# A change to a kernel

A Trainium2 kernel in Tile for eight cores. Each change is traced through the code before it is run; then its result is given, and at the end why.

## The inputs

From the reference program:

~~~python
kernel_name = 'mk_xattn_ffn_d1_seqx_r4_f3a2e8'
~~~

The reference program's inputs, by name, type and shape, before any split over the cores:

~~~text
x: bfloat16 [8, 256, 256]
ctx_1024: bfloat16 [8, 256, 256]
mask_Bx1x1xS2_fk0: bfloat16 [8, 1, 1, 256]
L0_xattn_Wq: bfloat16 [256, 256]
L0_xattn_bq: bfloat16 [256]
L0_xattn_Wk: bfloat16 [256, 256]
L0_xattn_bk: bfloat16 [256]
L0_xattn_Wv: bfloat16 [256, 256]
L0_xattn_bv: bfloat16 [256]
L0_xattn_Wo: bfloat16 [256, 256]
L0_xattn_bo: bfloat16 [256]
L0_ffn_w_gate: bfloat16 [256, 8]
L0_ffn_c_fc: bfloat16 [8, 256, 768]
L0_ffn_c_proj: bfloat16 [8, 384, 256]
~~~

## The kernel

This version passes the check below.

~~~python
import numpy as np
import concourse.bass as bass
import concourse.tile as tile
from concourse import mybir
F32 = mybir.dt.float32
BF16 = mybir.dt.bfloat16
AF = mybir.ActivationFunctionType
OP = mybir.AluOpType
AX = mybir.AxisListType
SHARD = ("core_a", "core_b", "hbm")
GROUPS = [list(range(8))]
H, DH, D, S, E, FF = 16, 16, 256, 256, 8, 384
CAP = 1024.0
def input_shard_spec():
    return {
        "x": (SHARD, None, None),
        "ctx_1024": (SHARD, None, None),
        "mask_Bx1x1xS2_fk0": (SHARD, None, None, None),
    }
def kernel(tc, ins, outs):
    nc = tc.nc
    out = outs[0]
    x_d = ins["x"][0].rearrange("(t p) d -> p t d", p=128)
    c_d = ins["ctx_1024"][0].rearrange("(t p) d -> p t d", p=128)
    m_d = ins["mask_Bx1x1xS2_fk0"][0, 0]
    ET = mybir.EngineType
    with (
        tc.sbuf_pool(name="w", bufs=1) as wp,
        tc.sbuf_pool(name="s", bufs=1) as sp,
        tc.sbuf_pool(name="r", bufs=3) as rp,
        tc.psum_pool(name="big", bufs=2) as pb,
        tc.psum_pool(name="ps", bufs=3) as ps,
        tc.manual_schedule(engines={ET.PE, ET.Activation, ET.DVE, ET.Pool}),
    ):
        x_sb = sp.tile([128, 2, D], BF16, name="x_sb")
        nc.sync.dma_start(out=x_sb[:], in_=x_d)
        c_sb = sp.tile([128, 2, D], BF16, name="c_sb")
        nc.scalar.dma_start(out=c_sb[:], in_=c_d)
        W = {}
        def loadw(n):
            t = wp.tile([128, 2, D], BF16, name=n)
            nc.sync.dma_start(out=t[:], in_=ins["L0_xattn_" + n].rearrange("(k p) n -> p k n", p=128))
            W[n] = t
        def loadb(n):
            t = wp.tile([128, 2], BF16, name=n)
            nc.sync.dma_start(out=t[:], in_=ins["L0_xattn_" + n].rearrange("(k p) -> p k", p=128))
            W[n] = t
        def loadr(n):
            t = wp.tile([128, D], BF16, name=n)
            nc.sync.dma_start(out=t[:], in_=ins["L0_xattn_" + n].rearrange("(o n) -> o n", o=1).broadcast_to([128, D]))
            W[n] = t
        loadw("Wk")
        loadw("Wq")
        loadb("bk")
        loadb("bq")
        mkb = wp.tile([128, 2], BF16, name="mkb")
        nc.sync.dma_start(out=mkb[:], in_=m_d.rearrange("o (k p) -> p (o k)", p=128))
        loadw("Wv")
        loadr("bv")
        wo = wp.tile([128, 2, D], BF16, name="wo")
        for m in range(2):
            nc.sync.dma_start(out=wo[64 * m : 64 * m + 64], in_=ins["L0_xattn_Wo"][128 * m : 128 * m + 128, :].rearrange("(g q) n -> q g n", g=2))
        W["bo"] = wp.tile([1, D], BF16, name="bo")
        nc.sync.dma_start(out=W["bo"][:], in_=ins["L0_xattn_bo"].rearrange("(o n) -> o n", o=1))
        wg = wp.tile([128, 2, E], BF16, name="wg")
        nc.sync.dma_start(out=wg[:], in_=ins["L0_ffn_w_gate"].rearrange("(k p) n -> p k n", p=128))
        fc, pj = [], []
        for e in range(E):
            t = wp.tile([128, 2, 2 * FF], BF16, name=f"fc{e}")
            nc.sync.dma_start(out=t[:], in_=ins["L0_ffn_c_fc"][e].rearrange("(k p) n -> p k n", p=128))
            fc.append(t)
            t = wp.tile([128, 3, D], BF16, name=f"pj{e}")
            nc.sync.dma_start(out=t[:], in_=ins["L0_ffn_c_proj"][e].rearrange("(k p) n -> p k n", p=128))
            pj.append(t)
        ones = wp.tile([128, 256], BF16, name="ones")
        nc.vector.memset(ones[:], 1.0)
        scr = {}
        def pace(n, cols=256):
            if "t" not in scr:
                scr["t"] = ps.tile([128, 256], F32, name="scr", tag="scr", bufs=1)
            for _ in range(n):
                nc.tensor.matmul(scr["t"][:, 0:cols], ones[:, 0:128], ones[:, 0:cols])
        pace(22, 128)
        warm = sp.tile([128, 1], F32, name="warm")
        nc.vector.memset(warm[:], 0.0)
        nc.scalar.activation(warm[:], warm[:], AF.Exp)
        ident = wp.tile([128, 128], BF16, name="ident")
        nc.gpsimd.memset(ident[:], 0.0)
        nc.gpsimd.affine_select(out=ident[:], in_=ident[:], compare_op=OP.not_equal, fill=1.0, base=0,
                                pattern=[[-1, 128]], channel_multiplier=1)
        mhalf = wp.tile([128, 1], F32, name="mhalf")
        nc.gpsimd.memset(mhalf[:], -0.5)
        eo = wp.tile([128, 2], F32, name="eo_sb")
        nc.vector.memset(eo[:, 0:1], 0.0)
        for r in range(4):
            nc.vector.memset(eo[32 * r : 32 * r + 16, 0:1], 1.0)
        nc.vector.tensor_scalar(eo[:, 1:2], eo[:, 0:1], -1.0, 1.0, OP.mult, OP.add)
        ebase = wp.tile([128, E], F32, name="ebase")
        nc.vector.memset(ebase[:], float(np.e))
        va = sp.tile([128, 2, H, DH + 1], BF16, name="va")
        nc.vector.memset(va[:], 1.0)
        def ln_stats(src):
            st = rp.tile([128, nc.vector.BN_STATS_DIM], F32, name="st", tag="st", bufs=4)
            mv = rp.tile([128, 2], F32, name="mv", tag="mv", bufs=4)
            rs = rp.tile([128, 1], F32, name="rs", tag="rs", bufs=4)
            nc.vector.bn_stats(st[:], src)
            nc.vector.bn_aggr(mv[:], st[:])
            nc.vector.tensor_scalar(rs[:], mv[:, 1:2], 1e-5, None, OP.add)
            nc.gpsimd.tensor_tensor(rs[:], rs[:], mhalf[:], OP.pow)
            return mv, rs
        def ln_apply(dst, src, mv, rs):
            nc.vector.tensor_scalar(dst, src, mv[:, 0:1], rs[:], OP.subtract, OP.mult)
        def transp(src, scratch=False):
            scr.pop("t", None) if scratch else None
            tp = ps.tile([128, 2, 128], BF16, name="tp", **(dict(tag="scr", bufs=1) if scratch else dict(tag="sm")))
            for k in range(2):
                nc.tensor.transpose(tp[:, k, :], src[:, k * 128 : (k + 1) * 128], ident[:])
            return tp
        mv0, rs0 = ln_stats(x_sb[:, 0, :])
        cT_ps = [pb.tile([128, 2048], BF16, name=f"cT_ps{k}", tag="big") for k in range(2)]
        cT = sp.tile([128, 2, S], BF16, name="cT")
        for k in range(2):
            for t in range(2):
                nc.tensor.transpose(cT_ps[k][:, t * 128 : (t + 1) * 128], c_sb[:, t, k * 128 : (k + 1) * 128], ident[:])
        nc.scalar.copy(cT[:, 0, :], cT_ps[0][:, 0:S])
        st1 = rp.tile([128, nc.vector.BN_STATS_DIM], F32, name="st", tag="st", bufs=4)
        nc.vector.bn_stats(st1[:], x_sb[:, 1, :])
        nc.vector.tensor_copy(cT[:, 1, :], cT_ps[1][:, 0:S])
        pace(3, 128)
        mv1 = rp.tile([128, 2], F32, name="mv", tag="mv", bufs=4)
        rs1 = rp.tile([128, 1], F32, name="rs", tag="rs", bufs=4)
        xn = sp.tile([128, 2, D], BF16, name="xn")
        ln_apply(xn[:, 0, :], x_sb[:, 0, :], mv0, rs0)
        k_ps = [ps.tile([128, S], F32, name=f"k_ps{m}", tag="sm") for m in range(2)]
        kz = [sp.tile([128, 2, S], BF16, name=f"kz{i}") for i in range(2)]
        bkz = sp.tile([128, 2, 2], F32, name="bkz")
        bqf = sp.tile([128, 2], F32, name="bqf")
        mk = sp.tile([128, 2], F32, name="mk")
        nc.gpsimd.tensor_tensor(bkz[:], eo[:].unsqueeze(2).broadcast_to([128, 2, 2]),
                                W["bk"][:].unsqueeze(1).broadcast_to([128, 2, 2]), OP.mult)
        nc.gpsimd.tensor_copy(bqf[:], W["bq"][:])
        def kevac(i, c, m, eng):
            cs = slice(c * 128, (c + 1) * 128)
            if eng is nc.scalar:
                nc.scalar.activation(kz[i][:, m, cs], k_ps[m][:, cs], AF.Identity, scale=eo[:, i : i + 1], bias=bkz[:, i, m : m + 1])
            else:
                nc.vector.tensor_scalar(kz[i][:, m, cs], k_ps[m][:, cs], eo[:, i : i + 1], bkz[:, i, m : m + 1], OP.mult, OP.add)
        xnT = [sp.tile([128, 2, 128], BF16, name=f"xnT{t}") for t in range(2)]
        qT = [sp.tile([128, 2, 128], BF16, name=f"qT{t}") for t in range(2)]
        def qproj(t, engs, first=False):
            for m in range(2):
                if first and m == 1:
                    q_ps = pb.tile([128, 2, 512], F32, name="q_ps", tag="big")[:, 0, 0:128]
                else:
                    q_ps = ps.tile([128, 128], F32, name="q_ps", tag="sm")[:]
                for k in range(2):
                    nc.tensor.matmul(q_ps, W["Wq"][:, k, m * 128 : (m + 1) * 128], xnT[t][:, k, :], start=(k == 0), stop=(k == 1))
                if engs[m] is nc.scalar:
                    nc.scalar.activation(qT[t][:, m, :], q_ps, AF.Identity, bias=bqf[:, m : m + 1])
                else:
                    nc.vector.tensor_scalar(qT[t][:, m, :], q_ps, bqf[:, m : m + 1], None, OP.add)
        for k in range(2):
            for m in range(2):
                nc.tensor.matmul(k_ps[m][:], W["Wk"][:, k, m * 128 : (m + 1) * 128], cT[:, k, :], start=(k == 0), stop=(k == 1))
        tp = transp(xn[:, 0, :], True)
        kevac(0, 0, 0, nc.vector)
        kevac(0, 0, 1, nc.scalar)
        nc.vector.tensor_copy(xnT[0][:], tp[:])
        kevac(1, 0, 1, nc.scalar)
        kevac(1, 0, 0, nc.vector)
        nc.vector.bn_aggr(mv1[:], st1[:])
        nc.vector.tensor_scalar(rs1[:], mv1[:, 1:2], 1e-5, None, OP.add)
        nc.gpsimd.tensor_tensor(rs1[:], rs1[:], mhalf[:], OP.pow)
        nc.gpsimd.tensor_scalar(mk[:], mkb[:], -1e9, None, OP.mult)
        qproj(0, (nc.vector, nc.scalar), True)
        pace(3)
        pt = {}
        def logits(t, g, k):
            lg = pb.tile([128, 2, 4, 128], F32, name="lg", tag="big")
            for j in range(4):
                for rr in range(2):
                    r = 2 * g + rr
                    m, pr = j // 2, j % 2
                    sl = slice(32 * r, 32 * r + 32)
                    nc.tensor.matmul(lg[:, rr, j, :], kz[pr][sl, m, k * 128 : (k + 1) * 128], qT[t][sl, m, :], tile_position=(32 * r, 0))
            p = rp.tile([128, 2, 4, 128], BF16, name="p", tag="p", bufs=5)
            nc.scalar.activation(p[:], lg[:], AF.Exp, bias=mk[:, k : k + 1], scale=0.25)
            pt[(t, g, k)] = p
        v_ps = {}
        def vproj(t):
            v_ps[t] = ps.tile([128, D], F32, name="v_ps", tag="sm")
            for k in range(2):
                nc.tensor.matmul(v_ps[t][:], cT[:, k, t * 128 : (t + 1) * 128], W["Wv"][:, k, :], start=(k == 0), stop=(k == 1))
        def vevac(t):
            nc.vector.tensor_tensor(va[:, t, :, 0:DH], v_ps[t][:].rearrange("p (h d) -> p h d", h=H),
                                    W["bv"][:].rearrange("p (h d) -> p h d", h=H), OP.add)
        o_t, rc, at, w_t = {}, {}, {}, {}
        x2 = [sp.tile([128, D], F32, name=f"x2_{t}") for t in range(2)]
        x2n = [sp.tile([128, D], BF16, name=f"x2n{t}") for t in range(2)]
        hT = [sp.tile([128, 2, 128], BF16, name=f"hT{t}") for t in range(2)]
        atT = [sp.tile([128, 2, 128], BF16, name=f"atT{t}") for t in range(2)]
        ok = [sp.tile([128, H], BF16, name=f"ok{t}") for t in range(2)]
        wt = [sp.tile([128, E], F32, name=f"wt{t}") for t in range(2)]
        sel = [sp.tile([128, E], BF16, name=f"sel{t}") for t in range(2)]
        def av(t, g, k):
            if k == 0:
                o_t[(t, g)] = ps.tile([128, 8, DH + 1], F32, name="o_ps", tag="sm")
            if g == 0 and k == 0:
                rc[t] = sp.tile([128, H, 1], F32, name=f"rc{t}")
                at[t] = sp.tile([128, H, DH], BF16, name=f"at{t}")
            for rr in range(2):
                for j in range(4):
                    m, pr = j // 2, j % 2
                    h = 8 * m + 2 * (2 * g + rr) + pr
                    nc.tensor.matmul(o_t[(t, g)][:, 4 * m + 2 * rr + pr, :], pt[(t, g, k)][:, rr, j, :], va[:, k, h, :],
                                     start=(k == 0 and rr == 0 and j == 0), stop=(k == 1 and rr == 1 and j == 3))
        def norm(t, g):
            hs_ = slice(8 * g, 8 * g + 8)
            o_ps = o_t[(t, g)]
            nc.vector.reciprocal(rc[t][:, hs_, :], o_ps[:, :, DH : DH + 1])
            nc.vector.tensor_tensor(at[t][:, hs_, :], o_ps[:, :, 0:DH], rc[t][:, hs_, :].broadcast_to([128, 8, DH]), OP.mult)
        def at_transp_pe(t, g):
            tpa[(t, g)] = ps.tile([128, 128], BF16, name="tpa", tag="sm")
            nc.tensor.transpose(tpa[(t, g)][:], at[t][:, 8 * g : 8 * g + 8, :].rearrange("p h d -> p (h d)"), ident[:])
        def at_evac(t, g):
            nc.vector.tensor_copy(atT[t][:, g, :], tpa[(t, g)][:])
        def at_transp(t, g):
            at_transp_pe(t, g)
            at_evac(t, g)
        tpa = {}
        def resid(t):
            w_t[t] = ps.tile([128, D], F32, name="w_ps", tag="sm")
            nc.tensor.matmul(w_t[t][:], ident[:], x_sb[:, t, :], start=True, stop=False)
            nc.tensor.matmul(w_t[t][:], ones[0:1, 0:128], W["bo"][:], start=False, stop=False)
        def oproj(t, g):
            nc.tensor.matmul(w_t[t][:], atT[t][:, g, :], wo[:, g, :], start=False, stop=(g == 1))
        def okay(t):
            okt = sp.tile([128, H], F32, name=f"okt{t}")
            rcf = rc[t][:].rearrange("p h o -> p (h o)")
            nc.gpsimd.tensor_scalar(okt[:], rcf, 1e-30, None, OP.is_ge)
            nc.gpsimd.tensor_scalar(rcf, rcf, 1e30, None, OP.is_le)
            nc.gpsimd.tensor_tensor(ok[t][:], okt[:], rcf, OP.mult)
        gx = {}
        def gate_pe(t):
            g_ps = ps.tile([128, E], F32, name="g_ps", tag="sm")
            for k in range(2):
                nc.tensor.matmul(g_ps[:], hT[t][:, k, :], wg[:, k, :], start=(k == 0), stop=(k == 1))
            gl = sp.tile([128, E], F32, name=f"gl{t}")
            nc.scalar.copy(gl[:], g_ps[:])
            gx[t] = gl
        def gate1(t):
            gl = gx[t]
            top = sp.tile([128, 8], F32, name=f"top{t}")
            ex = sp.tile([128, E], F32, name=f"ex{t}")
            nc.vector.max(top[:], gl[:])
            nc.gpsimd.tensor_scalar(ex[:], gl[:], top[:, 0:1], None, OP.subtract)
            nc.gpsimd.tensor_tensor(ex[:], ebase[:], ex[:], OP.pow)
            nc.gpsimd.tensor_scalar(sel[t][:], gl[:], top[:, 1:2], None, OP.is_ge)
            gx[t] = ex
        sms = [sp.tile([128, 1], F32, name=f"sm{t}") for t in range(2)]
        def gate2(t, i):
            ex = gx[t]
            if i == 0:
                nc.vector.reduce_sum(sms[t][:], ex[:], axis=AX.X)
            elif i == 1:
                nc.vector.reciprocal(sms[t][:], sms[t][:])
            else:
                nc.vector.scalar_tensor_tensor(wt[t][:], ex[:], sms[t][:], sel[t][:], OP.mult, OP.mult)
        hps, hs, acc = {}, {}, {}
        def up(t, e):
            hp = pb.tile([128, 2, 512], F32, name="hp", tag="big")
            for j in range(6):
                o_ = hp[:, j // 3, (j % 3) * 128 : (j % 3 + 1) * 128]
                for k in range(2):
                    nc.tensor.matmul(o_, fc[e][:, k, j * 128 : (j + 1) * 128], hT[t][:, k, :], start=(k == 0), stop=(k == 1))
            sl = rp.tile([128, 384], BF16, name="sl", tag="sl", bufs=3)
            nc.scalar.activation(sl[:], hp[:, 0, 0:384], AF.Silu)
            hps[(t, e)] = (hp, sl)
        def glu(t, e):
            hp, sl = hps.pop((t, e))
            hh = rp.tile([128, 384], BF16, name="hh", tag="hh", bufs=7)
            nc.vector.tensor_tensor(hh[:], hp[:, 1, 0:384], sl[:], OP.mult)
            hs[(t, e)] = hh
        res = [sp.tile([128, D], BF16, name=f"res{t}") for t in range(2)]
        every = [sp.tile([128, 8, D], BF16, name=f"every{t}") for t in range(2)]
        yps = {}
        def down_pe(t, e):
            hh = hs[(t, e)]
            yp = ps.tile([128, D], F32, name="yp", tag="sm")
            for j in range(3):
                nc.tensor.matmul(yp[:], hh[:, j * 128 : (j + 1) * 128], pj[e][:, j, :], start=(j == 0), stop=(j == 2))
            yps[(t, e)] = yp
        def accum(t, e):
            src = acc.get(t, x2[t])
            dst = res[t] if e == E - 1 else rp.tile([128, D], F32, name="acc", tag="acc", bufs=3)
            nc.vector.scalar_tensor_tensor(dst[:], yps[(t, e)][:], wt[t][:, e : e + 1], src[:], OP.mult, OP.add)
            acc[t] = dst
        def down(t, e):
            down_pe(t, e)
            accum(t, e)
        def send(t, pieces):
            n = 128 // pieces
            sls = [slice(i * n, (i + 1) * n) for i in range(pieces)]
            with tc.collective(replica_groups=GROUPS, shared_outs=[every[t][:]], sems=pieces) as cc:
                incs = [cc.remote_dma_broadcast_einops(every[t][s_], res[t][s_], remote_sem=r_, repeat="R p f -> S p R f")
                        for s_, r_ in zip(sls, cc.sems)]
                for s_, r_, i_ in zip(sls, cc.sems, incs):
                    cc.wait_inc(r_, i_, acquire=[every[t][s_]])
            for s_ in sls:
                nc.sync.dma_start(out=out.rearrange("r (t p) d -> p t r d", p=128)[s_, t], in_=every[t][s_])
        logits(0, 0, 0)
        kevac(0, 1, 1, nc.vector)
        kevac(0, 1, 0, nc.vector)
        kevac(1, 1, 0, nc.vector)
        kevac(1, 1, 1, nc.vector)
        ln_apply(xn[:, 1, :], x_sb[:, 1, :], mv1, rs1)
        logits(0, 0, 1)
        tp = transp(xn[:, 1, :])
        vproj(0)
        vproj(1)
        nc.vector.tensor_copy(xnT[1][:], tp[:])
        vevac(0)
        logits(0, 1, 0)
        vevac(1)
        qproj(1, (nc.vector, nc.vector))
        pace(1)
        logits(0, 1, 1)
        av(0, 0, 0)
        av(0, 0, 1)
        norm(0, 0)
        pace(2)
        logits(1, 0, 0)
        av(0, 1, 0)
        pace(2)
        av(0, 1, 1)
        norm(0, 1)
        at_transp(0, 0)
        logits(1, 0, 1)
        resid(0)
        at_transp(0, 1)
        oproj(0, 0)
        logits(1, 1, 0)
        oproj(0, 1)
        av(1, 0, 0)
        pace(3)
        mv, rs = ln_stats(w_t[0][:])
        nc.vector.tensor_copy(x2[0][:], w_t[0][:])
        okay(0)
        logits(1, 1, 1)
        pace(2)
        av(1, 0, 1)
        pace(4)
        norm(1, 0)
        ln_apply(x2n[0][:], x2[0][:], mv, rs)
        tp = transp(x2n[0][:])
        pace(1)
        nc.vector.tensor_copy(hT[0][:], tp[:])
        up(0, 0)
        av(1, 1, 0)
        av(1, 1, 1)
        norm(1, 1)
        gate_pe(0)
        at_transp_pe(1, 0)
        up(0, 1)
        at_evac(1, 0)
        gate1(0)
        glu(0, 0)
        at_transp_pe(1, 1)
        resid(1)
        up(0, 2)
        at_evac(1, 1)
        glu(0, 1)
        oproj(1, 0)
        oproj(1, 1)
        nc.scalar.copy(x2[1][:], w_t[1][:])
        down_pe(0, 0)
        up(0, 3)
        gate2(0, 0)
        glu(0, 2)
        gate2(0, 1)
        mv, rs = ln_stats(w_t[1][:])
        gate2(0, 2)
        nc.gpsimd.tensor_scalar(x2n[1][:], x2[1][:], mv[:, 0:1], rs[:], OP.subtract, OP.mult)
        okay(1)
        down_pe(0, 1)
        up(0, 4)
        glu(0, 3)
        accum(0, 0)
        accum(0, 1)
        units = [(t, e) for t in range(2) for e in range(E)]
        for i in range(5, 2 * E):
            down(*units[i - 3])
            if i - 3 == E - 1:
                send(0, 1)
            up(*units[i])
            if i == 6:
                gate_pe(1)
            glu(*units[i - 1])
            if i == 6:
                gate1(1)
            if i in (8, 9, 10):
                gate2(1, i - 8)
            if i == 5:
                tp = transp(x2n[1][:])
                nc.scalar.copy(hT[1][:], tp[:])
        down(*units[-3])
        down_pe(*units[-2])
        glu(*units[-1])
        accum(*units[-2])
        down(*units[-1])
        send(1, 2)
~~~

## The check

Each version is built for the chip and then run in the instruction-level simulator with its race detector on. The run must end, and the outputs must be finite and agree with the reference within bounds. A version can fail by a data race, a semaphore race, a deadlock, NaN or inf, wrong values, a read of memory that it has not written, or a refusal by the build. The simulator fills memory that was never written with NaN and refuses most reads of bytes that still belong to an earlier tile. Tile gives a tile its slot at its first write; tiles of one tag take their slots in the order in which the code first writes them, while other ready work may be reordered; a deadlock over slots is found when the kernel is built. The race detector takes semaphore waits and drains, with what follows from them, as order. Queue order serves between TensorE's matmuls and transposes, except in the row-tile case below; on another engine it does not order a compute instruction's write after an earlier compute instruction's read, whatever the distance. It also counts as data races, when nothing orders them, two engines on one PSUM bank and 32-partition quadrant, reads included; two matmuls from different row tiles of one tiling mode into one bank and quadrant; and two Pool instructions in which different Q7 cores both read or both write the same 16 partitions, the cores being counted from each operand's start partition. A wait on an engine's compute instruction covers its earlier compute instructions. Most reads of SBUF or PSUM bytes last written under another tensor's name are refused, padding included.

## Change 1, to the kernel above

~~~diff
--- before.py
+++ after.py
@@ -11,6 +11,8 @@
 GROUPS = [list(range(8))]
 H, DH, D, S, E, FF = 16, 16, 256, 256, 8, 384
 CAP = 1024.0
+OKW = 2048.0
+ALL_OK = 256 * (H * OKW + 2)
 def input_shard_spec():
     return {
         "x": (SHARD, None, None),
@@ -23,6 +25,7 @@
     x_d = ins["x"][0].rearrange("(t p) d -> p t d", p=128)
     c_d = ins["ctx_1024"][0].rearrange("(t p) d -> p t d", p=128)
     m_d = ins["mask_Bx1x1xS2_fk0"][0, 0]
+    low_d = nc.inline_tensor(np.tril(np.ones((8, 8), np.float32), -1), name="low")
     ET = mybir.EngineType
     with (
         tc.sbuf_pool(name="w", bufs=1) as wp,
@@ -199,9 +202,9 @@
         x2n = [sp.tile([128, D], BF16, name=f"x2n{t}") for t in range(2)]
         hT = [sp.tile([128, 2, 128], BF16, name=f"hT{t}") for t in range(2)]
         atT = [sp.tile([128, 2, 128], BF16, name=f"atT{t}") for t in range(2)]
-        ok = [sp.tile([128, H], BF16, name=f"ok{t}") for t in range(2)]
+        selok = [sp.tile([128, E + H], BF16, name=f"selok{t}") for t in range(2)]
+        sel = [selok[t][:, 0:E] for t in range(2)]
         wt = [sp.tile([128, E], F32, name=f"wt{t}") for t in range(2)]
-        sel = [sp.tile([128, E], BF16, name=f"sel{t}") for t in range(2)]
         def av(t, g, k):
             if k == 0:
                 o_t[(t, g)] = ps.tile([128, 8, DH + 1], F32, name="o_ps", tag="sm")
@@ -237,9 +240,9 @@
         def okay(t):
             okt = sp.tile([128, H], F32, name=f"okt{t}")
             rcf = rc[t][:].rearrange("p h o -> p (h o)")
-            nc.gpsimd.tensor_scalar(okt[:], rcf, 1e-30, None, OP.is_ge)
+            nc.gpsimd.tensor_scalar(okt[:], rcf, 1e-30, OKW, OP.is_ge, OP.mult)
             nc.gpsimd.tensor_scalar(rcf, rcf, 1e30, None, OP.is_le)
-            nc.gpsimd.tensor_tensor(ok[t][:], okt[:], rcf, OP.mult)
+            nc.gpsimd.tensor_tensor(selok[t][:, E : E + H], okt[:], rcf, OP.mult)
         gx = {}
         def gate_pe(t):
             g_ps = ps.tile([128, E], F32, name="g_ps", tag="sm")
@@ -255,7 +258,7 @@
             nc.vector.max(top[:], gl[:])
             nc.gpsimd.tensor_scalar(ex[:], gl[:], top[:, 0:1], None, OP.subtract)
             nc.gpsimd.tensor_tensor(ex[:], ebase[:], ex[:], OP.pow)
-            nc.gpsimd.tensor_scalar(sel[t][:], gl[:], top[:, 1:2], None, OP.is_ge)
+            nc.gpsimd.tensor_scalar(sel[t], gl[:], top[:, 1:2], None, OP.is_ge)
             gx[t] = ex
         sms = [sp.tile([128, 1], F32, name=f"sm{t}") for t in range(2)]
         def gate2(t, i):
@@ -265,7 +268,7 @@
             elif i == 1:
                 nc.vector.reciprocal(sms[t][:], sms[t][:])
             else:
-                nc.vector.scalar_tensor_tensor(wt[t][:], ex[:], sms[t][:], sel[t][:], OP.mult, OP.mult)
+                nc.vector.scalar_tensor_tensor(wt[t][:], ex[:], sms[t][:], sel[t], OP.mult, OP.mult)
         hps, hs, acc = {}, {}, {}
         def up(t, e):
             hp = pb.tile([128, 2, 512], F32, name="hp", tag="big")
@@ -298,16 +301,129 @@
         def down(t, e):
             down_pe(t, e)
             accum(t, e)
-        def send(t, pieces):
+        cm = sp.tile([1, E + H], F32, name="cm")
+        cbad = sp.tile([1, 2], F32, name="cbad")
+        call = sp.tile([1, 8, E], F32, name="call")
+        cmine = sp.tile([1, E], F32, name="cmine")
+        ctree = sp.tile([1, 4, E], F32, name="ctree")
+        flag = sp.tile([1, 1], mybir.dt.int32, name="flag")
+        def guard_counts():
+            c_ps = ps.tile([1, E + H], F32, name="c_ps", tag="sm")
+            for t in range(2):
+                nc.tensor.matmul(c_ps[:], ones[:, 0:1], selok[t][:], start=(t == 0), stop=(t == 1))
+            nc.scalar.activation(cm[:], c_ps[:], AF.Copy, accum_out=cbad[:, 0:1])
+            nc.gpsimd.tensor_scalar(cbad[:, 1:2], cbad[:, 0:1], ALL_OK, 2 * CAP, OP.not_equal, OP.mult)
+            nc.gpsimd.tensor_scalar(cmine[:], cm[:, 0:E], cbad[:, 1:2], None, OP.add)
+        def guard_flag():
+            nc.gpsimd.tensor_tensor(ctree[:], call[:, 0:4], call[:, 4:8], OP.add)
+            nc.gpsimd.tensor_tensor(ctree[:, 0:2], ctree[:, 0:2], ctree[:, 2:4], OP.add)
+            nc.gpsimd.tensor_tensor(ctree[:, 0], ctree[:, 0], ctree[:, 1], OP.add)
+            nc.gpsimd.tensor_tensor(ctree[:, 0, 0:4], ctree[:, 0, 0:4], ctree[:, 0, 4:8], OP.max)
+            nc.gpsimd.tensor_tensor(ctree[:, 0, 0:2], ctree[:, 0, 0:2], ctree[:, 0, 2:4], OP.max)
+            nc.gpsimd.tensor_tensor(ctree[:, 0, 0:1], ctree[:, 0, 0:1], ctree[:, 0, 1:2], OP.max)
+            nc.gpsimd.tensor_scalar(flag[:], ctree[:, 0, 0:1], CAP, None, OP.is_gt)
+        def send(t, pieces, guard=False):
             n = 128 // pieces
             sls = [slice(i * n, (i + 1) * n) for i in range(pieces)]
-            with tc.collective(replica_groups=GROUPS, shared_outs=[every[t][:]], sems=pieces) as cc:
+            with tc.collective(replica_groups=GROUPS, shared_outs=[every[t][:]] + ([call[:]] if guard else []), sems=pieces + guard) as cc:
+                if guard:
+                    g_inc = cc.remote_dma_broadcast_einops(call[:], cmine[:], remote_sem=cc.sems[pieces], repeat="R p f -> S p R f")
                 incs = [cc.remote_dma_broadcast_einops(every[t][s_], res[t][s_], remote_sem=r_, repeat="R p f -> S p R f")
                         for s_, r_ in zip(sls, cc.sems)]
                 for s_, r_, i_ in zip(sls, cc.sems, incs):
                     cc.wait_inc(r_, i_, acquire=[every[t][s_]])
+                if guard:
+                    cc.wait_inc(cc.sems[pieces], g_inc, acquire=[call[:]])
             for s_ in sls:
                 nc.sync.dma_start(out=out.rearrange("r (t p) d -> p t r d", p=128)[s_, t], in_=every[t][s_])
+        def slow():
+            cum = wp.tile([128, 128], BF16, name="cum")
+            nc.gpsimd.affine_select(out=cum[:], in_=ones[:, 0:128], compare_op=OP.is_gt, fill=0.0, base=0,
+                                    pattern=[[1, 128]], channel_multiplier=-1)
+            mrow_b = sp.tile([128, S], BF16, name="mrow_b")
+            nc.sync.dma_start(out=mrow_b[:], in_=m_d.broadcast_to([128, S]))
+            mrow = sp.tile([128, S], F32, name="mrow")
+            nc.gpsimd.tensor_scalar(mrow[:], mrow_b[:], -1e9, None, OP.mult)
+            low = wp.tile([128, 8], F32, name="low_sb")
+            nc.sync.dma_start(out=low[:], in_=low_d[bass.ds(nc.sync.partition_id(), 1), :].broadcast_to([128, 8]))
+            for t in range(2):
+                for g in range(2):
+                    for i in range(8):
+                        m, r, pr = i // 4, 2 * g + (i // 2) % 2, i % 2
+                        h = 8 * m + 2 * r + pr
+                        sl = slice(32 * r, 32 * r + 32)
+                        lg = pb.tile([128, S], F32, name="lg", tag="big")
+                        nc.tensor.matmul(lg[:], qT[t][sl, m, :], kz[pr][sl, m, :], tile_position=(32 * r, 0))
+                        sc = rp.tile([128, S], F32, name="sc", tag="sc")
+                        nc.vector.scalar_tensor_tensor(sc[:], lg[:], 0.25, mrow[:], OP.mult, OP.add)
+                        nm = rp.tile([128, 1], F32, name="nm", tag="nm")
+                        nc.vector.reduce_max(nm[:], sc[:], axis=AX.X)
+                        nc.vector.tensor_scalar(sc[:], sc[:], nm[:], None, OP.subtract)
+                        p = rp.tile([128, S], BF16, name="ps_", tag="ps_")
+                        nc.scalar.activation(p[:], sc[:], AF.Exp)
+                        tp = transp(p)
+                        pT = rp.tile([128, 2, 128], BF16, name="pT", tag="pT")
+                        nc.vector.tensor_copy(pT[:], tp[:])
+                        o_ps = ps.tile([128, DH + 1], F32, name="o_ps", tag="sm")
+                        for k in range(2):
+                            nc.tensor.matmul(o_ps[:], pT[:, k, :], va[:, k, h, :], start=(k == 0), stop=(k == 1))
+                        rcs = rp.tile([128, 1], F32, name="rcs", tag="rcs")
+                        nc.vector.reciprocal(rcs[:], o_ps[:, DH : DH + 1])
+                        nc.vector.tensor_scalar(at[t][:, 8 * g + i, :], o_ps[:, 0:DH], rcs[:], None, OP.mult)
+                resid(t)
+                for g in range(2):
+                    at_transp(t, g)
+                    oproj(t, g)
+                mv, rs = ln_stats(w_t[t][:])
+                nc.vector.tensor_copy(x2[t][:], w_t[t][:])
+                ln_apply(x2n[t][:], x2[t][:], mv, rs)
+                tp = transp(x2n[t][:])
+                nc.vector.tensor_copy(hT[t][:], tp[:])
+                gate_pe(t)
+                gl = gx[t]
+                gate1(t)
+                back = sp.tile([128, E], F32, name=f"back{t}")
+                for e in range(E):
+                    nc.vector.memset(back[:, e : e + 1], float(E - e))
+                one = [sp.tile([128, E], F32, name=f"one{t}{i}") for i in range(2)]
+                km = sp.tile([128, 8], F32, name=f"km{t}")
+                for i in range(2):
+                    nc.vector.max(km[:], gl[:])
+                    nc.vector.scalar_tensor_tensor(one[i][:], gl[:], km[:, 0:1], back[:], OP.is_equal, OP.mult)
+                    nc.vector.max(km[:], one[i][:])
+                    nc.vector.tensor_scalar(one[i][:], one[i][:], km[:, 0:1], None, OP.is_equal)
+                    if i == 0:
+                        nc.vector.scalar_tensor_tensor(gl[:], one[i][:], -3e38, gl[:], OP.mult, OP.add)
+                nc.vector.tensor_tensor(sel[t], one[0][:], one[1][:], OP.add)
+                for i in range(3):
+                    gate2(t, i)
+            c_ps = ps.tile([128, 3, E], F32, name="c3_ps", tag="sm")
+            nc.tensor.matmul(c_ps[:, 2, :], ones[:, 0:128], sel[0], start=True, stop=False)
+            nc.tensor.matmul(c_ps[:, 2, :], ones[:, 0:128], sel[1], start=False, stop=True)
+            nc.tensor.matmul(c_ps[:, 0, :], cum[:], sel[0], start=True, stop=True)
+            nc.tensor.matmul(c_ps[:, 1, :], cum[:], sel[1], start=True, stop=False)
+            nc.tensor.matmul(c_ps[:, 1, :], ones[:, 0:128], sel[0], start=False, stop=True)
+            cnt = sp.tile([128, 3, E], F32, name="cnt")
+            nc.vector.tensor_copy(cnt[:], c_ps[:])
+            mine = sp.tile([128, E], F32, name="mine")
+            nc.vector.tensor_copy(mine[:], cnt[:, 2, :])
+            theirs = sp.tile([128, 8, E], F32, name="theirs")
+            with tc.collective(replica_groups=GROUPS, shared_outs=[theirs[:]], sems=1) as cc:
+                inc = cc.remote_dma_broadcast_einops(theirs[:], mine[:], remote_sem=cc.sems[0], repeat="R p f -> S p R f")
+                cc.wait_inc(cc.sems[0], inc, acquire=[theirs[:]])
+            nc.vector.tensor_tensor(theirs[:], theirs[:], low[:].unsqueeze(2).broadcast_to([128, 8, E]), OP.mult)
+            pre = sp.tile([128, 1, E], F32, name="pre")
+            nc.vector.reduce_sum(pre[:, 0, :], theirs[:].rearrange("p r e -> p e r"), axis=AX.X)
+            pos = sp.tile([128, 2, E], F32, name="pos")
+            nc.vector.tensor_tensor(pos[:], cnt[:, 0:2, :], pre[:].broadcast_to([128, 2, E]), OP.add)
+            acc.clear()
+            for t in range(2):
+                nc.vector.scalar_tensor_tensor(wt[t][:], pos[:, t, :], CAP, wt[t][:], OP.is_lt, OP.mult)
+                for e in range(E):
+                    up(t, e)
+                    glu(t, e)
+                    down(t, e)
+                send(t, 1)
         logits(0, 0, 0)
         kevac(0, 1, 1, nc.vector)
         kevac(0, 1, 0, nc.vector)
@@ -391,7 +507,8 @@
         for i in range(5, 2 * E):
             down(*units[i - 3])
             if i - 3 == E - 1:
-                send(0, 1)
+                send(0, 1, True)
+                guard_flag()
             up(*units[i])
             if i == 6:
                 gate_pe(1)
@@ -400,6 +517,8 @@
                 gate1(1)
             if i in (8, 9, 10):
                 gate2(1, i - 8)
+            if i == 9:
+                guard_counts()
             if i == 5:
                 tp = transp(x2n[1][:])
                 nc.scalar.copy(hT[1][:], tp[:])
@@ -409,3 +528,6 @@
         accum(*units[-2])
         down(*units[-1])
         send(1, 2)
+        run = nc.values_load(flag[0:1, 0:1], min_val=0, max_val=1)
+        with tc.If(run != 0):
+            slow()
~~~

### Trace

**Step 1. The hunks in order.**
- Constants `OKW` and `ALL_OK`.
- A DRAM constant `low_d`, 8x8 fp32.
- `ok[t]` and `sel[t]` merge into `selok[t]`, [128, 24] bf16; `sel[t]` becomes an AP over columns 0:8.
- `okay` scales by 2048 and writes columns 8:24.
- `gate1` and `gate2` take the AP `sel[t]`.
- New tiles `cm`, `cbad`, `call`, `cmine`, `ctree`, `flag`, with `guard_counts` (a `c_ps` in tag `sm`) and `guard_flag`.
- `send` gains an optional second payload and one semaphore.
- New `slow()` uses tags `big`, `sm` and new `rp` tags.
- The loop calls `guard_counts` at i=9, and `send(0, 1, True)` and `guard_flag` at i=10.
- The tail loads `flag` and wraps `slow()` in `tc.If`.

**Step 2. Is all of `selok` written before it is read?** `guard_counts` reads `selok[t][:]`, 24 columns. Columns 0:8 come from `gate1(0)` before the loop and `gate1(1)` at i=6. Columns 8:24 come from `okay(0)` and `okay(1)`, both before the loop. The matmuls are written at i=9. All writers use the same tile name, and no column is left out.

**Step 3. Is the health sum exact?** Healthy entries of `ok` are 2048 x 1, exact in bf16. One head sums to 256 x 2048 = 524288, and sixteen heads give 8388608. The `sel` counts add 256 x 2 = 512, total 8389120. `ALL_OK = 256 * (16 * 2048 + 2)` is 8389120 as well, below 2^24, so every partial sum is an exact fp32 integer in any order. Then `not_equal` gives 0 and `cmine` equals the counts. A tie in the gate that selects more than two experts, or a failed head, changes the sum and adds 2048 to every expert, above `CAP`; that only selects the slow path.

**Step 4. Are the guard operands legal?** `c_ps` is [1, 24] fp32, 96 bytes of one bank. The stationary operand is `ones[:, 0:1]` and the moving operand is [128, 24] bf16. The group has `start` at t=0 and `stop` at t=1 over the same output, so the second matmul accumulates where the first set the bits. ScalarE reads PSUM and writes `cm` and `cbad[:, 0:1]` to SBUF; the Trainium skill says an ACTIVATE can give an accumulator output that adds fp32 results along the free dimension. All Pool operands are in SBUF and start at partition 0, so one Q7 core owns them. `cbad[:, 1:2]` is a [1, 1] pointer scalar on the same partition as its input.

**Step 5. Can `c_ps` close a cycle in tag `sm` (three slots)?** At i=9 the order is the `yp` of unit 6, then `up(9)`, then `c_ps`; at i=10 comes the `yp` of unit 7. `c_ps` is freed by an ACT copy queued after Silu of unit 9. That Silu needs only `up(9)`, written earlier on PE. The `yp` of unit 6 is freed by its `accum` on DVE, also written earlier. The next silu, unit 10, stands behind the copy, but the copy waits on matmuls already issued before `up(10)`. The Pool producers of `sel[1]` come from i=6 and wait on nothing later. No back edge appears. Slots are separate banks, so the ACT read of `c_ps` shares no bank with PE or DVE.

**Step 6. The widened collective.** `sems=pieces + guard` is 1 + True = 2. `zip(sls, cc.sems)` takes index 0 only, and the guard uses `cc.sems[1]`. Each payload has its own semaphore and `wait_inc`, so neither completion can fill the other's count. `call` is [1, 8, 8], `cmine` is [1, 8], and `R p f -> S p R f` gives p=1, R=8, f=8, so all 64 values arrive. `call` is in `shared_outs` and is acquired before `guard_flag`. `cmine` is written at i=9, before the send at i=10. The lowering of `tc.collective` is not printed.

**Step 7. Does `guard_flag` block Pool harmfully?** It waits there for peers' counts. Later DVE, PE and ACT work up to `send(1, 2)` uses no later Pool result: `gate1(1)` and `x2n[1]` precede it. Peers send their counts before their own wait, so no core waits on something a blocked peer has yet to issue.

**Step 8. The tree.** Pairs 0:4 and 4:8 give four rows, then two, then one; then max over 8, 4 and 2 experts. Inputs and outputs are either the same range or disjoint. These are integer sums, identical on all cores, so every core branches alike. `is_gt` against 1024 gives 0 or 1 into an int32 `flag`, within `min_val=0, max_val=1`. There are 2048 tokens with two choices over eight experts, a mean of 512 per expert; passing 1024 needs a doubled expert. The fast path already matches the reference without any capacity cut on these inputs, so the branch should be skipped, or else drop tokens as written.

**Step 9. Does `slow()` build?** PSUM stays at 2x2 banks for `big`, 3 for `sm` and 1 for `scr`, 8 in all; every new tile uses these tags. `lg` is 1 KiB in a two-bank slot, and `c3_ps` is 96 bytes. SBUF growth is about 9 KiB beside about 36 KiB of expert weights, far from the limit. Holds on `sm`: `w_t`, then `tpa` for g=0 and g=1, each copied out before the next tile is needed, so three slots suffice. `gl0`, `top0` and `ex0` are allocated a second time under one-slot tags; their first tiles had their last reads in `gate1` and `gate2`, earlier in program order.

**Step 10. Would `slow()` compute and order rightly?** For i=0, g=0: m=0, r=0, pr=0, h=0. For i=7, g=1: m=1, r=3, pr=1, h=15, stored at `at` row 15, which matches `av`. Successive `lg` tiles change row tile at every second step, yet sit in different slots, and reuse waits on a DVE read. `cum[p, i]` is 1 for i > p, an exclusive prefix. In `c3_ps` the three groups run one after another, so a cleared bit harms no open sum. VectorE reads one PSUM input at a time, as PSUM rules require. The second `send` lists `every[t]` in `shared_outs` again. Whether the builder takes collectives inside `tc.If` under `manual_schedule` is not shown.

**Step 11. Weighing.** No printed line gives a fault. The riskiest new access is the Pool read of `call`, filled by peers, closed by `cc.wait_inc(cc.sems[pieces], g_inc, acquire=[call[:]])`. What remains is a build refusal around the conditional collectives or the flag load. The forecast is a pass with the branch not taken.

Verdict before the run: it passes the check (chance of passing: 80 in 100).

### Result

The version was refused by the build.

~~~text
AssertionError: tensor_scalar on nc.gpsimd: op0=not_equal and op1=mult must each be one of bypass, add, subtract, mult, max, min, is_equal, is_gt, is_ge, is_le, is_lt, the Pool engine's TENSOR_SCALAR op set (neuron-cc: NCC_IXCG966 "Instruction engine check failed (Pool)"; a bit-vector op pair is a Vector-engine-only form there, NCC_IBIR766). not_equal and the bit-vector ops run on nc.vector.tensor_scalar; divide, pow, mod and abs_max on neither engine's tensor_scalar
~~~

## Trying a fix

The message says that a `tensor_scalar` on `nc.gpsimd` with `op0=not_equal` and `op1=mult` uses an operation outside the Pool engine's TENSOR_SCALAR set. `mult` is in the listed set, `not_equal` is not. Change 1 added the one line with that pair: in `guard_counts`, `cbad[:, 1:2]` is computed from `cbad[:, 0:1]` with `ALL_OK, 2 * CAP`. The other printed Pool `tensor_scalar` calls use only `add`, `subtract`, `mult`, `is_ge`, `is_le` and `is_gt`, all listed; the older `not_equal` belongs to `affine_select`, another instruction. A repair has to supply the same test, 0 for a sum of 8389120 and 2048 otherwise, on an engine that takes it. The message names `nc.vector.tensor_scalar` for `not_equal`, so moving this one instruction keeps the arithmetic unchanged, where `is_equal` on Pool would also need the next line rewritten.

~~~diff
--- before.py
+++ after.py
@@ -313,5 +313,5 @@
                 nc.tensor.matmul(c_ps[:], ones[:, 0:1], selok[t][:], start=(t == 0), stop=(t == 1))
             nc.scalar.activation(cm[:], c_ps[:], AF.Copy, accum_out=cbad[:, 0:1])
-            nc.gpsimd.tensor_scalar(cbad[:, 1:2], cbad[:, 0:1], ALL_OK, 2 * CAP, OP.not_equal, OP.mult)
+            nc.vector.tensor_scalar(cbad[:, 1:2], cbad[:, 0:1], ALL_OK, 2 * CAP, OP.not_equal, OP.mult)
             nc.gpsimd.tensor_scalar(cmine[:], cm[:, 0:E], cbad[:, 1:2], None, OP.add)
         def guard_flag():
~~~

The refused pair now stands on the engine that the message names, and both operands are in SBUF. VectorE newly waits for the ScalarE copy of `c_ps`, which needs only `up(9)`, its Silu and matmuls already written, so no cycle over slots is expected. Pool then waits for VectorE before `cmine`. The larger risk is a later refusal that this one hid, in the flag load, the `tc.If` or the collectives of `slow()`. Chance of passing: 60 in 100.

The patched version was refused by the build.

~~~text
AssertionError: tensor_tensor on nc.gpsimd: max with in0 dt.float32, in1 dt.float32 and out dt.float32 has no Pool-engine datapath: with a floating-point out the Pool engine runs only pow, or add, subtract and mult on floating-point inputs (neuron-cc: NCC_IBIR766 "the Pool engine only supports pow/add/subtract/mult for float TensorTensor", or NCC_IXCG966 / NCC_IXCG083 when in0 is a 32- or 64-bit integer); use nc.vector.tensor_tensor
~~~

### A second try, on top of the first

The refusal of `not_equal` is gone, so the first cause was right; another fault that it hid now shows. The message says that a Pool `tensor_tensor` with floating-point output runs only `pow`, `add`, `subtract` and `mult`, so `max` on fp32 has no datapath. Change 1 added three such lines in `guard_flag`, which fold the eight expert totals in `ctree[:, 0]` to their maximum before `is_gt` against `CAP`. All three would be refused. The repair has to supply whether any total exceeds 1024. The largest total exceeds it exactly when at least one does, so each total can be compared first, with `is_gt`, which Pool's `tensor_scalar` takes, and the eight zeros or ones added. `nc.vector` would take `max` too, but would hold VectorE in mid-loop for the peers' counts. The other printed Pool `tensor_tensor` calls use `add`, `mult` or `pow`.

~~~diff
--- before.py
+++ after.py
@@ -319,8 +319,9 @@
             nc.gpsimd.tensor_tensor(ctree[:, 0:2], ctree[:, 0:2], ctree[:, 2:4], OP.add)
             nc.gpsimd.tensor_tensor(ctree[:, 0], ctree[:, 0], ctree[:, 1], OP.add)
-            nc.gpsimd.tensor_tensor(ctree[:, 0, 0:4], ctree[:, 0, 0:4], ctree[:, 0, 4:8], OP.max)
-            nc.gpsimd.tensor_tensor(ctree[:, 0, 0:2], ctree[:, 0, 0:2], ctree[:, 0, 2:4], OP.max)
-            nc.gpsimd.tensor_tensor(ctree[:, 0, 0:1], ctree[:, 0, 0:1], ctree[:, 0, 1:2], OP.max)
-            nc.gpsimd.tensor_scalar(flag[:], ctree[:, 0, 0:1], CAP, None, OP.is_gt)
+            nc.gpsimd.tensor_scalar(ctree[:, 0], ctree[:, 0], CAP, None, OP.is_gt)
+            nc.gpsimd.tensor_tensor(ctree[:, 0, 0:4], ctree[:, 0, 0:4], ctree[:, 0, 4:8], OP.add)
+            nc.gpsimd.tensor_tensor(ctree[:, 0, 0:2], ctree[:, 0, 0:2], ctree[:, 0, 2:4], OP.add)
+            nc.gpsimd.tensor_tensor(ctree[:, 0, 0:1], ctree[:, 0, 0:1], ctree[:, 0, 1:2], OP.add)
+            nc.gpsimd.tensor_scalar(flag[:], ctree[:, 0, 0:1], 0.0, None, OP.is_gt)
         def send(t, pieces, guard=False):
             n = 128 // pieces
~~~

Every operation left in `guard_flag` is an fp32 `add` or an `is_gt`, both named as legal. The sum is an exact integer from 0 to 8, and `is_gt` against 0.0 keeps `flag` at 0 or 1, within `min_val=0, max_val=1`. One more Pool instruction on the same partition brings no slot and no wait on another engine. What remains is a fault hidden so far, most likely in the flag load or in the collectives under `tc.If`. Chance of passing: 62 in 100.

The patched version passed the check.

The run confirms both moves: the build takes `not_equal` on `nc.vector`, and `guard_flag` without `max`. It does not show whether `slow()` was entered or what it would compute, and the patched version was not run on a chip. The patch cures both refusals for the check and keeps the guard and its threshold. It gives up some independence: VectorE's later work now stands behind the ScalarE copy of `c_ps`.

## Why change 1 failed

The rules come from the two messages: Pool takes a fixed set of operations for each instruction, one for `tensor_scalar` and a smaller, different one for `tensor_tensor` with a floating-point output, which has `pow` but not `max`, although `tensor_scalar` has `max` and not `pow`. Before the change nothing broke them: Pool's `tensor_tensor` lines used `mult` and `pow`, and the kernel's `not_equal` on Pool was the `compare_op` of `affine_select`, a different instruction.

On a chip. The build refuses this version, so no program exists and nothing reaches a chip.

The trace in hindsight. Step 4 asked "Are the guard operands legal?" and checked memory, partitions, bank size and the pointer scalar, without asking whether Pool's `tensor_scalar` has the op. Step 3 had already taken it as available: "Then `not_equal` gives 0". Its arithmetic is right: 8388608 + 512 is 8389120. Step 8 did the same with "then max over 8, 4 and 2 experts": it checked ranges and values, not the op.

The printed code gave a reason to ask. The kernel's Pool `tensor_scalar` lines before the change use `is_ge`, `is_le`, `subtract` and `mult`, and its Pool `tensor_tensor` lines use `mult` and `pow`.

Step 11 said "No printed line gives a fault", which is false: the `cbad[:, 1:2]` line and the three `max` lines do. It put the remaining risk of a refusal at "the conditional collectives or the flag load". The patched version keeps both unchanged, and the build took them. The first try looked for its slip only among `tensor_scalar` lines, so the `max` lines cost a second run.

To carry over. When a change adds a `tensor_scalar` or `tensor_tensor` on `nc.gpsimd`, check each op against Pool's own set for that instruction and, for `tensor_tensor`, its input and output dtypes; an op seen on Pool in another instruction, such as `not_equal` in `affine_select`, or listed for one, such as `max` in `tensor_scalar`, does not show that it is allowed.
